# Experts phase: one switch table replaces two plan tables, and the second half of the first-layer weight cut moves to the GpSimd engine with its own semaphore

A Trainium2 kernel in raw Bass, reviewed for correctness before it was run.

## The reference

~~~python
import numpy as np
import jax
import jax.numpy as jnp
def _softmax(x, axis=-1):
    return jax.nn.softmax(x, axis=axis)
def _gelu(x):
    return jax.nn.gelu(x, approximate=True)
def _silu(x):
    return jax.nn.silu(x)
def _sigmoid(x):
    return jax.nn.sigmoid(x)
def _layernorm(x, axis=-1, eps=1e-05):
    m = jnp.mean(x, axis=axis, keepdims=True)
    v = jnp.var(x, axis=axis, keepdims=True)
    return (x - m) / jnp.sqrt(v + eps)
def _scatter_add(tgt, idx, src, axis=0):
    return tgt.at[idx].add(src)
def _segment_sum(src, seg, n):
    return jax.ops.segment_sum(src, seg, n)
kernel_name = 'mk_flamingo_gated_d1_seqx_r4_9675d2'
def setup_inputs(seed: int=0):
    np.random.seed(seed)
    _w = jnp.asarray
    def _rec_inputs():
        import jax
        import jax.numpy as jnp
        _rk = jax.random.key(seed)
        x = -0.0005146 + 1 * jax.random.normal(jax.random.fold_in(_rk, 1), (4, 1024, 256), jnp.float32)
        _lenS = 1024 - jax.random.randint(jax.random.fold_in(_rk, 7), (4,), 0, max(1, 1024 // 4) + 1, jnp.int32)
        _lenS2 = 64 - jax.random.randint(jax.random.fold_in(_rk, 8), (4,), 0, max(1, 64 // 4) + 1, jnp.int32)
        _ctx_768P = jax.random.normal(jax.random.fold_in(_rk, 11), (4, 16, 192), jnp.float32)
        _ctx_768c = jax.random.dirichlet(jax.random.fold_in(_rk, 511), 0.3 * jnp.ones((16,), jnp.float32), (4, 64))
        _ctx_768t = jnp.einsum('bsk,bkd->bsd', _ctx_768c, _ctx_768P)
        _ctx_768t = _ctx_768t * jax.lax.rsqrt(jnp.mean(jnp.square(_ctx_768t)) + 1e-12) * 0.953939
        ctx_768 = -0.00040386 + 0.999972 * (_ctx_768t + 0.3 * jax.random.normal(jax.random.fold_in(_rk, 611), (4, 64, 192), jnp.float32))
        _validS = jnp.arange(1024)[None, :] < _lenS[:, None]
        _validS2 = jnp.arange(64)[None, :] < _lenS2[:, None]
        _causal = jnp.tril(jnp.ones((1024, 1024), dtype=bool))
        mask_BxS2_bk0 = jnp.logical_not(jnp.broadcast_to(_validS2[:, :], (4, 64)))
        _g = jax.random.normal(jax.random.fold_in(_rk, 9001), (2, 1), jnp.float32)
        _g = jnp.sign(_g) * jnp.maximum(jnp.abs(_g), 1.0) + (_g == 0) * 1.0
        g_xattn = _g[0]
        g_ffn = _g[1]
        return (x, ctx_768, mask_BxS2_bk0, g_xattn, g_ffn)
    x, ctx_768, mask_BxS2_bk0, g_xattn, g_ffn = _rec_inputs()
    def _L0_xattn_setup():
        import jax, jax.numpy as jnp
        import numpy as np
        DIM_IN, DIM_LAT, DIM_HEAD = (192, 256, 64)
        INNER = max(DIM_LAT, DIM_IN)
        HEADS = INNER // DIM_HEAD
        SCALE = DIM_HEAD ** (-0.5)
        RMS_EPS = 1e-08
        LN_EPS = 1e-05
        def layernorm(x, g, b):
            mu = jnp.mean(x, axis=-1, keepdims=True)
            var = jnp.mean((x - mu) ** 2, axis=-1, keepdims=True)
            return (x - mu) * jax.lax.rsqrt(var + LN_EPS) * g + b
        def rmsnorm(x, gamma):
            norm = jnp.sqrt(jnp.sum(x * x, axis=-1, keepdims=True)) * x.shape[-1] ** (-0.5)
            return x / jnp.maximum(norm, RMS_EPS) * gamma
        key = jax.random.key(seed)
        ks = jax.random.split(key, 12)
        b, n, m = (4, 1024, 128)
        x = jax.random.normal(ks[0], (b, n, DIM_IN), jnp.float32)
        latents = jax.random.normal(ks[1], (b, m, DIM_LAT), jnp.float32)
        mask = jax.random.randint(ks[2], (b, n), 0, 2).astype(bool)
        s = lambda k, sh, fan: jax.random.normal(k, sh, jnp.float32) * fan ** (-0.5)
        return {'x': x, 'latents': latents, 'mask': mask, 'ln_x_g': jnp.ones((DIM_IN,), jnp.float32), 'ln_x_b': jnp.zeros((DIM_IN,), jnp.float32), 'ln_l_g': jnp.ones((DIM_LAT,), jnp.float32), 'ln_l_b': jnp.zeros((DIM_LAT,), jnp.float32), 'qn_g': jnp.ones((DIM_HEAD,), jnp.float32), 'kn_g': jnp.ones((DIM_HEAD,), jnp.float32), 'Wq': s(ks[3], (INNER, DIM_LAT), DIM_LAT), 'Wkv': s(ks[4], (2 * INNER, DIM_IN), DIM_IN), 'Wlkv': s(ks[5], (2 * INNER, DIM_LAT), DIM_LAT), 'Wo': s(ks[6], (DIM_LAT, INNER), INNER), 'bo': jnp.zeros((DIM_LAT,), jnp.float32)}
    _L0_xattn_all = _L0_xattn_setup()
    _L0_xattn_in = {k: v for k, v in _L0_xattn_all.items() if k in ('ln_x_g', 'ln_x_b', 'ln_l_g', 'ln_l_b', 'qn_g', 'kn_g', 'Wq', 'Wkv', 'Wlkv', 'Wo', 'bo')}
    del _L0_xattn_all
    def _L0_ffn_setup():
        import jax, jax.numpy as jnp
        import numpy as np
        EMBED_DIM = 256
        HIDDEN_DIM = 1024
        NUM_EXPERTS = 8
        TOP_K = 2
        key = jax.random.key(seed)
        ks = jax.random.split(key, 4)
        std1 = float(np.sqrt(2.0 / EMBED_DIM))
        std2 = float(np.sqrt(2.0 / HIDDEN_DIM))
        x = jax.random.normal(ks[0], (1, 512, EMBED_DIM), dtype=jnp.float32)
        w_router = jax.random.normal(ks[1], (EMBED_DIM, NUM_EXPERTS), dtype=jnp.float32) * 0.02
        w1 = jax.random.normal(ks[2], (NUM_EXPERTS, EMBED_DIM, HIDDEN_DIM), dtype=jnp.float32) * std1
        b1 = jnp.zeros((NUM_EXPERTS, HIDDEN_DIM), dtype=jnp.float32)
        w2 = jax.random.normal(ks[3], (NUM_EXPERTS, HIDDEN_DIM, EMBED_DIM), dtype=jnp.float32) * std2
        b2 = jnp.zeros((NUM_EXPERTS, EMBED_DIM), dtype=jnp.float32)
        return {'x': x, 'w_router': w_router, 'w1': w1, 'b1': b1, 'w2': w2, 'b2': b2}
    _L0_ffn_all = _L0_ffn_setup()
    _L0_ffn_in = {k: v for k, v in _L0_ffn_all.items() if k in ('w_router', 'w1', 'b1', 'w2', 'b2')}
    del _L0_ffn_all
    return {'x': x, 'ctx_768': ctx_768, 'mask_BxS2_bk0': mask_BxS2_bk0, 'g_xattn': g_xattn, 'g_ffn': g_ffn, 'L0_xattn_ln_x_g': _L0_xattn_in['ln_x_g'], 'L0_xattn_ln_x_b': _L0_xattn_in['ln_x_b'], 'L0_xattn_ln_l_g': _L0_xattn_in['ln_l_g'], 'L0_xattn_ln_l_b': _L0_xattn_in['ln_l_b'], 'L0_xattn_qn_g': _L0_xattn_in['qn_g'], 'L0_xattn_kn_g': _L0_xattn_in['kn_g'], 'L0_xattn_Wq': _L0_xattn_in['Wq'], 'L0_xattn_Wkv': _L0_xattn_in['Wkv'], 'L0_xattn_Wlkv': _L0_xattn_in['Wlkv'], 'L0_xattn_Wo': _L0_xattn_in['Wo'], 'L0_xattn_bo': _L0_xattn_in['bo'], 'L0_ffn_w_router': _L0_ffn_in['w_router'], 'L0_ffn_w1': _L0_ffn_in['w1'], 'L0_ffn_b1': _L0_ffn_in['b1'], 'L0_ffn_w2': _L0_ffn_in['w2'], 'L0_ffn_b2': _L0_ffn_in['b2']}
def reference(x, ctx_768, mask_BxS2_bk0, g_xattn, g_ffn, L0_xattn_ln_x_g, L0_xattn_ln_x_b, L0_xattn_ln_l_g, L0_xattn_ln_l_b, L0_xattn_qn_g, L0_xattn_kn_g, L0_xattn_Wq, L0_xattn_Wkv, L0_xattn_Wlkv, L0_xattn_Wo, L0_xattn_bo, L0_ffn_w_router, L0_ffn_w1, L0_ffn_b1, L0_ffn_w2, L0_ffn_b2):
    import jax
    import jax.numpy as jnp
    def _L0_xattn_ref(x, latents, mask, ln_x_g, ln_x_b, ln_l_g, ln_l_b, qn_g, kn_g, Wq, Wkv, Wlkv, Wo, bo):
        import jax, jax.numpy as jnp
        import numpy as np
        DIM_IN, DIM_LAT, DIM_HEAD = (192, 256, 64)
        INNER = max(DIM_LAT, DIM_IN)
        HEADS = INNER // DIM_HEAD
        SCALE = DIM_HEAD ** (-0.5)
        RMS_EPS = 1e-08
        LN_EPS = 1e-05
        def layernorm(x, g, b):
            mu = jnp.mean(x, axis=-1, keepdims=True)
            var = jnp.mean((x - mu) ** 2, axis=-1, keepdims=True)
            return (x - mu) * jax.lax.rsqrt(var + LN_EPS) * g + b
        def rmsnorm(x, gamma):
            norm = jnp.sqrt(jnp.sum(x * x, axis=-1, keepdims=True)) * x.shape[-1] ** (-0.5)
            return x / jnp.maximum(norm, RMS_EPS) * gamma
        b, n, _ = x.shape
        m = latents.shape[1]
        xn = layernorm(x, ln_x_g, ln_x_b)
        ln = layernorm(latents, ln_l_g, ln_l_b)
        q = ln @ Wq.T
        kv = jnp.concatenate([xn @ Wkv.T, ln @ Wlkv.T], axis=1)
        k, v = (kv[..., :INNER], kv[..., INNER:])
        split_heads = lambda t: t.reshape(t.shape[0], t.shape[1], HEADS, DIM_HEAD).transpose(0, 2, 1, 3)
        q, k, v = (split_heads(q), split_heads(k), split_heads(v))
        qn = rmsnorm(q, qn_g) * SCALE
        kn = rmsnorm(k, kn_g)
        attn = jnp.einsum('bhid,bhjd->bhij', qn, kn)
        full_mask = jnp.pad(mask, ((0, 0), (0, m)), constant_values=True)
        attn = jnp.where(full_mask[:, None, None, :], attn, -jnp.finfo(attn.dtype).max)
        attn = jax.nn.softmax(attn, axis=-1)
        out = jnp.einsum('bhij,bhjd->bhid', attn, v)
        out = out.transpose(0, 2, 1, 3).reshape(b, m, INNER)
        return out @ Wo.T + bo
    def _L0_ffn_ref(x, w_router, w1, b1, w2, b2):
        import jax, jax.numpy as jnp
        import numpy as np
        EMBED_DIM = 256
        HIDDEN_DIM = 1024
        NUM_EXPERTS = 8
        TOP_K = 2
        orig_shape = x.shape
        xf = x.reshape(-1, EMBED_DIM)
        logits = xf @ w_router
        probs = jax.nn.softmax(logits, axis=-1)
        topk_w, topk_idx = jax.lax.top_k(probs, TOP_K)
        mask = jax.nn.one_hot(topk_idx, NUM_EXPERTS, dtype=xf.dtype)
        weights = jnp.sum(topk_w[..., None] * mask, axis=1)
        h = jnp.einsum('te,ieh->tih', xf, w1) + b1
        h = jax.nn.gelu(h)
        out = jnp.einsum('tih,ihe->tie', h, w2) + b2
        out = jnp.sum(out * weights[..., None], axis=1)
        return out.reshape(orig_shape)
    x = x + jnp.tanh(g_xattn[0]) * _L0_xattn_ref(ctx_768, _layernorm(x, axis=-1), mask_BxS2_bk0, L0_xattn_ln_x_g, L0_xattn_ln_x_b, L0_xattn_ln_l_g, L0_xattn_ln_l_b, L0_xattn_qn_g, L0_xattn_kn_g, L0_xattn_Wq, L0_xattn_Wkv, L0_xattn_Wlkv, L0_xattn_Wo, L0_xattn_bo)
    x = x + jnp.tanh(g_ffn[0]) * _L0_ffn_ref(_layernorm(x, axis=-1), L0_ffn_w_router, L0_ffn_w1, L0_ffn_b1, L0_ffn_w2, L0_ffn_b2)
    return x
_drawn_inputs = setup_inputs
def setup_inputs(seed=0):
    import zlib
    import numpy as np
    out = dict(_drawn_inputs(seed))
    spreads = {'L0_xattn_ln_x_g': (1.0, 0.6),
     'L0_xattn_ln_x_b': (0.0, 0.764),
     'L0_xattn_ln_l_g': (1.0, 0.2),
     'L0_xattn_ln_l_b': (0.0, 0.1),
     'L0_xattn_qn_g': (1.0, 0.2),
     'L0_xattn_kn_g': (1.0, 0.2),
     'L0_xattn_bo': (0.0, 0.1),
     'L0_ffn_b1': (0.0, 0.347),
     'L0_ffn_b2': (0.0, 0.356)}
    factors = {'ctx_768': 2.919, 'L0_xattn_Wkv': 2.823}
    for name, (base, spread) in spreads.items():
        noise = np.random.default_rng([zlib.crc32(name.encode()), seed]).standard_normal(out[name].shape)
        drawn = base * np.exp(spread * noise) if base else spread * noise
        out[name] = jnp.asarray(drawn.astype(out[name].dtype))
    for name, factor in factors.items():
        out[name] = (out[name] * factor).astype(out[name].dtype)
    return out
~~~

## The kernel before

This version passed the check below.

Parts that the change does not touch are left out, as marked.

~~~python
from contextlib import ExitStack
import concourse.bass as bass
from concourse import mybir
F32 = mybir.dt.float32
F32R = mybir.dt.float32r
BF16 = mybir.dt.bfloat16
I32 = mybir.dt.int32
U8 = mybir.dt.uint8
ALU = mybir.AluOpType
ACT = mybir.ActivationFunctionType
AX = mybir.AxisListType.X
P = 128
def flamingo_gated_layer(nc, x, ctx_768, mask, g_xattn, g_ffn, ln_x_g, ln_x_b, ln_l_g, ln_l_b, qn_g, kn_g,
                         Wq, Wkv, Wlkv, Wo, bo, w_router, w1, b1, w2, b2, out):
    B, S, D = x.shape
    _, SC, DC = ctx_768.shape
    DH = qn_g.shape[0]
    H = Wq.shape[0] // DH
    NE = w_router.shape[1]
    HID = w1.shape[2]
    T = S // P
    NT = T + 1
    EC = D // P
    QK = 2 * H * DH
    HALF = S // 2
    HT = T // 2
    GROUPS_W = 6
    LATENT_GROUPS = 2 * EC
    GROUPS = LATENT_GROUPS + 2
    KT = NT
    NI = H * KT
    BLOCK = 32
    OUT_SLOTS = 3
    NP_RING = 3
    POOL_LO = (17, 19, 25, 27)
    AHEAD = 2
    EPS, RMS_EPS = 1e-5, 1e-8
    SCALE = float(DH) ** -0.5
    SAFE = 60.0
    TM = 256
    MH = TM // P
    NTOK = B * S
    REGION = NTOK + TM
    ROW = D + 2
    HC = HID // P
    NTILES = 2 * NTOK // TM + NE - 1
    routed = nc.dram_tensor("routed", (NE * REGION, ROW), F32).ap()
    total = nc.dram_tensor("total", (NTOK + TM, D), F32).ap()
    persistent = ExitStack()
    with persistent, nc.allow_non_contiguous_dma(reason="columns of parameters, a few bytes each"):
        pad_rows = persistent.enter_context(nc.sbuf_tensor("pad_rows", [P, MH, ROW], F32))
        pad_at = persistent.enter_context(nc.sbuf_tensor("pad_at", [P, NE], I32))
        tile_count = persistent.enter_context(nc.sbuf_tensor("tile_count", [P, 1], I32))
        tile_row = persistent.enter_context(nc.sbuf_tensor("tile_row", [P, NTILES], I32))
        tile_expert = persistent.enter_context(nc.sbuf_tensor("tile_expert", [P, NTILES], I32))
        tile_last = persistent.enter_context(nc.sbuf_tensor("tile_last", [P, NTILES], I32))
        b1_raw = persistent.enter_context(nc.sbuf_tensor("b1_raw", [P, HC], F32))
        b2_raw = persistent.enter_context(nc.sbuf_tensor("b2_raw", [P, D], F32))
        ident = persistent.enter_context(nc.sbuf_tensor("ident", [P, P], F32))
        xr = persistent.enter_context(nc.sbuf_tensor("xr", [P, T, D], F32))
        xn = persistent.enter_context(nc.sbuf_tensor("xn", [P, T, D], F32))
        Q1 = persistent.enter_context(nc.sbuf_tensor("Q1", [P, H, S], F32R))
        K1 = persistent.enter_context(nc.sbuf_tensor("K1", [P, H, S + P], F32R))
        flat = lambda a: a[:].rearrange("p a b -> p (a b)")
        w1_raw = flat(xr).rearrange("p (c h) -> p c h", c=EC)
        w2_raw = flat(xn).rearrange("p (c d) -> p c d", c=HC)
        w1_hi, w1_lo = (flat(Q1)[:, k * EC * HID:(k + 1) * EC * HID].rearrange("p (c h) -> p c h", c=EC) for k in range(2))
        w2_hi, w2_lo = (flat(K1)[:, k * HC * D:(k + 1) * HC * D].rearrange("p (c d) -> p c d", c=HC) for k in range(2))
        w1_parts = [tuple(w[:, :, k * HID // 2:(k + 1) * HID // 2] for w in (w1_raw, w1_hi, w1_lo)) for k in range(2)]
        w2_parts = [tuple(w[:, k * HC // 2:(k + 1) * HC // 2, :] for w in (w2_raw, w2_hi, w2_lo)) for k in range(2)]
        with ExitStack() as ctx:
            def sb(name, shape, dt=F32):
                return ctx.enter_context(nc.sbuf_tensor(name, shape, dt))
            def sem(name):
                return ctx.enter_context(nc.semaphore(name))
# ... lines 76 to 175 left out
            psS = [ctx.enter_context(nc.psum_tensor(f"psS{i}", [P, S], F32)) for i in range(2)]
            psO = [ctx.enter_context(nc.psum_tensor(f"psO{i}", [P, S], F32)) for i in range(2)]
# ... lines 178 to 248 left out
            NCONST = 16
            NPOOL = 17
            ROUTE = 21
            block = ctx.enter_context(nc.Block())
            def load_sequence(sp, b):
                sp.dma_start(xr[:], x[bass.ds(b, 1)].rearrange("a (t p) d -> p (a t) d", p=P)).then_inc(seq_loaded, 16)
                sp.dma_start(cr[:], ctx_768[bass.ds(b, 1)].rearrange("a s d -> (a s) d")).then_inc(seq_loaded, 16)
                sp.dma_start(mask_u8[:], mask[bass.ds(b, 1)].rearrange("a s -> s a")).then_inc(seq_loaded, 16)
            def store_tokens(sp, b):
                sp.wait_ge(x2_ready, b * T + T)
                sp.dma_start(total[bass.ds(b * S, S)].rearrange("(t p) d -> p t d", p=P), xb[:]).then_inc(x2_stored, 16)
            def value_slots(V, t, p):
                return V[0:p, t, :].rearrange("p (i s d) -> p i s d", i=H // 2, s=3)[:, :, 0:3:2, :]
            def halves(odd):
                return (slice(DH, P), slice(0, DH)) if odd else (slice(0, DH), slice(DH, P))
            def turned_heads(t, keep):
                ps, n = psS[t % 2], P if t < T else SC
                pairs = lambda c: ps[keep, c:c + H // 2 * n].rearrange("p (h n) -> p h n", h=H // 2)
                return pairs(0), pairs(H // 2 * P), slice(t * P, t * P + n)
            def wait_probabilities(eng, b, i):
                before = sum(k < i for k in POOL_LO)
                if i in POOL_LO:
                    eng.wait_ge(p_ready_pool, b * len(POOL_LO) + (before + 1))
                else:
                    eng.wait_ge(p_ready, b * (NI - len(POOL_LO)) + (i - before + 1))
            def probabilities_lo(eng, b, i):
                p = P if i % KT < T else SC
                eng.wait_ge(exp_done, b * NI + (i + 1))
                return eng.tensor_tensor(p_lo[i % NP_RING][0:p, :], p_f32[i % 2][0:p, :],
                                         p_hi[i % NP_RING][0:p, :].bitcast(F32), ALU.subtract)
            def normed_row(eng, b, t):
                if t == 0:
                    eng.wait_ge(rstd2_ready, b + 1)
                    eng.sem_inc(passed, 1)
                eng.tensor_scalar(rows[0][:, t, 0:D], xb[:, t, :], mv2[:, t, 0:1], rstd2[:, t:t + 1], ALU.subtract,
                                  ALU.mult).then_inc(y_ready, 1)
            def norm_group(g):
                if g >= LATENT_GROUPS:
# ... lines 287 to 311 left out
            def _(sp):
# ... lines 313 to 331 left out
                ):
                    sp.dma_start(dst, src).then_inc(consts_loaded, 16)
                sp.dma_start(b1_raw[:], b1[0].rearrange("(c p) -> p c", p=P)).then_inc(raw_loaded, 16)
                sp.dma_start(b2_raw[:], b2[0:1].to_broadcast([P, D])).then_inc(raw_loaded, 16)
                sp.wait_ge(zero_ready, 1)
                sp.dma_start(total[NTOK:NTOK + TM].rearrange("(t p) d -> p t d", p=P),
                             pad_rows[:, :, 0:D]).then_inc(dump_zeroed, 16)
                with sp.Fori(0, B - 1) as b:
                    sp.wait_ge(xn_ready, b * 3 + 3)
# ... lines 341 to 346 left out
                sp.wait_ge(xn_ready, B * 3)
                sp.dma_start(w1_raw, w1[0].rearrange("(c p) h -> p c h", p=P)).then_inc(raw_loaded, 16)
                store_tokens(sp, B - 1)
                sp.wait_ge(logits_done, B)
                sp.dma_start(w2_raw, w2[0].rearrange("(c p) d -> p c d", p=P)).then_inc(raw_loaded, 16)
                sp.wait_ge(pads_known, 1)
                for e in range(NE):
                    at = sp.value_load(pad_at[0:1, e:e + 1], min_val=0, max_val=NE * REGION - TM)
                    sp.dma_start(routed[bass.ds(at, TM)].rearrange("(m p) r -> p m r", p=P), pad_rows[:]).then_inc(pads_filled, 16)
                sp.wait_ge(pads_filled, 16 * NE)
                sp.wait_ge(x2_stored, 16 * B)
                sp.wait_ge(dump_zeroed, 16)
                sp.wait_ge(raw_loaded, 64)
            @block.gpsimd
            def _(pool):
# ... lines 362 to 369 left out
                for a, value in ((wst_c[:, :, DC:2 * P], 0.0), (cn[:, DC:2 * P], 0.0), (lc_hi[:, :, SC:P], 0.0), (lc_lo[:, :, SC:P], 0.0),
                                 (K1[:, :, S + SC:S + P], 0.0), (K2[:, :, S + SC:S + P], 0.0), (V_hi[:], 1.0), (V_lo[:], 0.0)):
                    pool.memset(a if a.dtype == F32 else a.bitcast(F32), value).then_inc(pool_const, 1)
                pool.iota(iota_i[:, 0:8], [[1, 8]], base=0, channel_multiplier=0).then_inc(iota_done, 1)
                pool.iota(iota_i[:, 8:16], [[P, 8]], base=0, channel_multiplier=1).then_inc(iota_done, 1)
# ... lines 375 to 544 left out
            def _(dve):
# ... lines 546 to 551 left out
                def norm_variance(b):
# ... lines 553 to 558 left out
                    dve.tensor_scalar(var_in[:, 0:T], mv[:, 0:T, 1], 1.0 + EPS, EPS * EPS, ALU.mult, ALU.add)
                    dve.tensor_scalar(var_in[0:SC, T:NT], mv[0:SC, T, 1:2], EPS, None, ALU.add).then_inc(var_ready, 1)
                def norm_rows(b, part):
                    if part == 0:
                        dve.wait_ge(rstd_ready, b + 1)
                        dve.tensor_scalar(cn[:, 0:DC], cr[:], mv[0:SC, T, 0:1], rstd[0:SC, T:NT], ALU.subtract,
                                          ALU.mult).then_inc(xn_ready, 1)
                    for t in range(part * HT, part * HT + HT):
                        ins = dve.tensor_scalar(xn[:, t, :], xr[:, t, :], mv[:, t, 0:1], rstd[:, t:t + 1], ALU.subtract, ALU.mult)
                    ins.then_inc(xn_ready, 1)
                NORM_STEPS = (17, 18, 19, 25, 27)
# ... lines 570 to 576 left out
                def mask_to_bias(b, first=False):
                    if not first:
                        dve.wait_ge(exp_done, b * NI)
                        dve.sem_inc(passed, 1)
                    dve.tensor_scalar(mask_bias[:], mask_u8[:], 3e38, -3e38, ALU.mult, ALU.add).then_inc(mask_cut, 1)
                    dve.wait_ge(mask_cut, b + 1)
                    dve.tensor_tensor(mask_bias[:], mask_bias[:], shift[0:SC, :], ALU.min).then_inc(mask_ready, 1)
                def norm_lo(b, g):
                    dve.wait_ge(ln_hi_ready, b * GROUPS + (g + 1))
                    src, hi, lo = norm_group(g)
                    dve.tensor_tensor(lo, src, hi.bitcast(F32), ALU.subtract).then_inc(ln_ready, 1)
                def front(b, with_last):
                    def mean_squares(t):
# ... lines 590 to 593 left out
                        dve.tensor_reduce(ss[0:p, t % 2, 0:n], sq[0:p, t % 2, 0:n * DH].rearrange("p (h d) -> p h d", d=DH),
                                          AX, ALU.add).then_inc(ss_ready, 1)
                        dve.wait_ge(ss_ready, b * NT + (t + 1))
                        dve.tensor_scalar(ssm[0:p, t % 2, 0:n], ss[0:p, t % 2, 0:n], 1.0 / DH, RMS_EPS * RMS_EPS, ALU.mult,
                                          ALU.max).then_inc(ssm_ready, 1)
                        v0 = QK if t < T else H * DH
                        dve.tensor_tensor(value_slots(V_lo, t, p),
                                          psO[t % 2][0:p, v0:v0 + H * DH].rearrange("p (i s d) -> p i s d", i=H // 2, s=2),
                                          value_slots(V_hi, t, p).bitcast(F32), ALU.subtract).then_inc(v_ready, 1)
                    def scale_heads(t):
                        p, n = (P, 8) if t < T else (SC, H)
# ... lines 605 to 638 left out
                def attention(b, between):
# ... lines 640 to 649 left out
                    def quotients(h, n):
# ... lines 651 to 656 left out
                        dve.tensor_tensor(attf[v0:v0 + DH, h // 2, cols], psO[h % 2][v0:v0 + DH, cols], den[v0:v0 + DH, cols],
                                          ALU.mult).then_inc(o_read, 1)
                    def attention_lo(c, n):
                        cols = slice(n * HALF, (n + 1) * HALF)
                        dve.wait_ge(att_hi_ready, b * 2 * EC + (2 * c + n + 1))
                        dve.tensor_tensor(att_lo[:, c, cols], attf[:, c, cols], att_hi[:, c, cols].bitcast(F32),
                                          ALU.subtract).then_inc(att_ready, 1)
                    for i in range(NI):
                        if i not in POOL_LO:
# ... lines 666 to 680 left out
                def residual(b, t):
# ... lines 682 to 684 left out
                    dve.scalar_tensor_tensor(out=xb[:, t, :], in0=out_psum(t), scalar=gate[:, 0:1], in1=xb[:, t, :],
                                             op0=ALU.mult, op1=ALU.add).then_inc(x2_ready, 1)
                def second_stats(b, t):
                    dve.wait_ge(x2_ready, b * T + (t + 1))
                    dve.bn_stats(st2[:, t, :], xb[:, t, :]).then_inc(st2_ready, 1)
                def second_variance(b):
# ... lines 691 to 695 left out
                    dve.wait_ge(mv2_ready, b + 1)
                    dve.tensor_scalar(var2[:], mv2[:, :, 1], EPS, None, ALU.add).then_inc(var2_ready, 1)
                wide = lambda a: a.unsqueeze(2).to_broadcast([P, T, NE])
                experts = expert_id[:].unsqueeze(1).to_broadcast([P, T, NE])
# ... lines 700 to 729 left out
                def router_rows(b):
                    then_step = stepper(b, 17)
                    dve.tensor_tensor(chosen[:].rearrange("p (t e) -> p t e", t=T), hot[:, 0], hot[:, 1],
                                      ALU.add).then_inc(chosen_ready, 1)
                    for k in range(2):
                        dve.tensor_scalar(rows[k][:, :, D:D + 1].rearrange("p t a -> p (t a)"), token_id[:], 0.0, None, ALU.add)
# ... lines 736 to 739 left out
                def router_slots(b):
                    then_step = stepper(b, 18)
                    dve.wait_ge(rank_done, b + 1)
                    for t in range(T):
                        dve.tensor_tensor(base[:, t + 1, :], base[:, t, :], psO[1][:, HALF + t * NE:HALF + (t + 1) * NE],
                                          ALU.add).then_inc(base_ready, 1)
                        dve.wait_ge(base_ready, b * (T + 2) + (t + 1))
                    then_step(dve.tensor_tensor(slot[:], psO[1][:, 0:T * NE].rearrange("p (t e) -> p t e", t=T), base[:, 0:T, :], ALU.add))
                    then_step(dve.tensor_tensor(slot[:], slot[:], region0[:].unsqueeze(1).to_broadcast([P, T, NE]), ALU.add))
                    then_step(dve.tensor_tensor(slot_hot[:], hot[:], slot[:].unsqueeze(1).to_broadcast([P, 2, T, NE]), ALU.mult))
                    dve.tensor_reduce(slot_f[:], slot_hot[:], AX, ALU.add).then_inc(base_ready, 1)
                    dve.wait_ge(base_ready, b * (T + 2) + T + 1)
                    dve.tensor_copy(base[:, 0, :], base[:, T, :]).then_inc(base_ready, 1)
# ... lines 753 to 769 left out
                dve.tensor_copy(tile_id[:], tile_i[:])
                dve.tensor_scalar(region0[:], iota_i[:, 0:8], float(REGION), None, ALU.mult).then_inc(dve_const, 1)
                for g, (src, hi, lo) in enumerate(weight_groups()):
                    dve.wait_ge(w_hi_ready, g + 1)
                    dve.tensor_tensor(lo, src, hi.bitcast(F32), ALU.subtract).then_inc(w_ready, 1)
                norm_part(0, 3)
                norm_part(0, 4)
                dve.wait_ge(consts_loaded, 16 * NCONST)
                dve.tensor_tensor(qg_row[:], qg_row[:], kg_row[:], ALU.mult).then_inc(dve_const, 1)
                dve.scalar_tensor_tensor(out=gqk[:], in0=qg[:], scalar=SCALE, in1=kg[:], op0=ALU.mult,
                                         op1=ALU.mult).then_inc(dve_const, 1)
                dve.wait_ge(dve_const, 2)
                dve.tensor_reduce(shift[:], qg_row[:], AX, ALU.max, apply_absolute_value=True).then_inc(dve_const, 1)
                dve.wait_ge(gate_ready, 1)
                dve.tensor_scalar(tbo[:], bo_row[:], gate[:, 0:1], None, ALU.mult).then_inc(dve_const, 1)
                dve.wait_ge(dve_const, 4)
                dve.tensor_scalar(shift[:], shift[:], -SCALE * DH, SAFE, ALU.mult, ALU.add).then_inc(dve_const, 1)
                dve.wait_ge(dve_const, 6)
                dve.tensor_scalar(shift[:], shift[:], 0.0, None, ALU.min).then_inc(dve_const, 1)
# ... lines 789 to 791 left out
                dve.tensor_scalar(pad_rows[:, :, D:D + 1].rearrange("p m a -> p (m a)"), iota_i[:, 8:8 + MH],
                                  float(NTOK), None, ALU.add).then_inc(dve_const, 1)
                mask_to_bias(0, first=True)
                for g in range(LATENT_GROUPS):
# ... lines 796 to 832 left out
                plan_step = [0]
                def then_plan(ins):
                    plan_step[0] += 1
                    ins.then_inc(plan_ready, 1)
# ... lines 837 to 839 left out
                count = base[:, 0, :]
                dve.tensor_tensor(pad_at[:], count, region0[:], ALU.add).then_inc(pads_known, 1)
                then_plan(dve.tensor_scalar(tiles_i[:], count, float(TM - 1), None, ALU.add))
                then_plan(dve.tensor_scalar(tiles_i[:], tiles_i[:], TM.bit_length() - 1, None, ALU.arith_shift_right))
# ... lines 844 to 846 left out
                for e in range(1, NE):
                    then_plan(dve.tensor_tensor(ends[:, e:e + 1], ends[:, e - 1:e], tiles[:, e:e + 1], ALU.add))
                then_plan(dve.tensor_tensor(begun[:], wide_e(tile_id[:]), wide_t(ends[:]), ALU.is_ge))
                then_plan(dve.tensor_tensor(jumped[:], begun[:], wide_t(jump[:]), ALU.mult))
                then_plan(dve.tensor_reduce(row_f[:], jumped[:], AX, ALU.add))
                then_plan(dve.scalar_tensor_tensor(out=row_f[:], in0=tile_id[:], scalar=float(TM), in1=row_f[:], op0=ALU.mult,
                                                   op1=ALU.add))
                dve.tensor_copy(tile_row[:], row_f[:])
                dve.tensor_reduce(expert_f[:], begun[:, :, 0:NE - 1], AX, ALU.add)
                then_plan(dve.tensor_scalar(tile_id[:], tile_id[:], 1.0, None, ALU.add))
                then_plan(dve.tensor_tensor(begun[:], wide_e(tile_id[:]), wide_t(ends[:]), ALU.is_equal))
                then_plan(dve.tensor_reduce(last_f[:], begun[:, :, 0:NE - 1], AX, ALU.add))
                dve.tensor_copy(tile_expert[:], expert_f[:])
                dve.tensor_copy(tile_count[:], ends[:, NE - 1:NE])
                then_plan(dve.tensor_copy(tile_last[:], last_f[:]))
                for k, (raw, hi, lo) in enumerate(w1_parts + w2_parts):
                    dve.wait_ge(first_hi_ready, k + 1)
                    dve.tensor_tensor(lo, raw, hi.bitcast(F32), ALU.subtract).then_inc(first_cut, 1)
            @block.tensor
            def _(pe):
                pe.wait_ge(ident_ready, 2)
                pe.wait_ge(pool_const, NPOOL)
                pe.wait_ge(weights_loaded, 64)
                rows_qk = [wst_q[:, 0], wst_q[:, 1], wst_l[:, 0], wst_l[:, 1]]
                rows_v = [wst_l[:, 2], wst_l[:, 3]]
                turned = [(psS[0], c * HALF + j * P, rows_qk[j][:, c * P:(c + 1) * P], c) for c in range(EC) for j in range(4)]
                turned += [(psS[1], c * D + j * P, rows_v[j][:, c * P:(c + 1) * P], 2) for c in range(EC) for j in range(2)]
# ... lines 874 to 895 left out
                def front(b, with_router):
                    def turn_context():
# ... lines 898 to 901 left out
                        for c in range(2):
                            pe.transpose(psS[0][:, c * HALF:c * HALF + SC], cn[:, c * P:(c + 1) * P], ident[0:SC, 0:SC]).then_inc(xT_done, 1)
                    def project(t):
                        if t in (0, HT, T):
# ... lines 906 to 1016 left out
                attention(0, False)
                with pe.Fori(1, B) as b:
                    turn_latents(b)
                    project_out(b - 1)
                    front(b, True)
                    attention(b, True)
                project_out(B - 1)
                for hb in range(2):
                    pe.wait_ge(x2_ready, B * T)
                    turn_rows(B - 1, hb)
                logits(B - 1)
                ranks(B - 1)
        experts_phase(nc, (tile_count, tile_row, tile_expert, tile_last), pad_rows, ident,
                      (b1_raw, b2_raw, w1_raw, w2_raw), ((w1_hi, w1_lo), (w2_hi, w2_lo)), (w1_parts, w2_parts),
                      w1, b1, w2, b2, routed, total, out)
def experts_phase(nc, plan, pad_rows, ident, raw, cut_weights, parts, w1, b1, w2, b2, routed, total, out):
    NE, D, HID = w1.shape
    EC, HC = D // P, HID // P
    MH, ROW = pad_rows.shape[1:]
    TM = MH * P
    REGION = routed.shape[0] // NE
    NTOK = REGION - TM
    NQ = HC // 2
    tile_count, tile_row, tile_expert, tile_last = plan
    b1_raw, b2_raw, w1_raw, w2_raw = raw
    w1_parts, w2_parts = parts
    (w1_hi, w1_lo), (w2_hi, w2_lo) = cut_weights
    NTILES = tile_row.shape[1]
    with ExitStack() as ctx:
        def sb(name, shape, dt=F32):
            return ctx.enter_context(nc.sbuf_tensor(name, shape, dt))
        def sem(name):
            return ctx.enter_context(nc.semaphore(name))
        b1_col = sb("b1_col", [P, HC])
        b2_row = sb("b2_row", [P, D])
        xrow = sb("xrow", [P, MH, ROW])
# ... lines 1053 to 1062 left out
        psH = [ctx.enter_context(nc.psum_tensor(f"psH{i}", [P, 2 * TM], F32)) for i in range(NQ)]
        psX = ctx.enter_context(nc.psum_tensor("psX", [P, EC, TM], F32))
        psY = [ctx.enter_context(nc.psum_tensor(f"psY{i}", [P, 512], F32)) for i in range(MH)]
        x_loaded = sem("x_loaded")
        xT_done = sem("xT_done2")
        meta_taken = sem("meta_taken")
        meta_moved = sem("meta_moved")
        xT_hi_ready = sem("xT_hi_ready")
        xT_ready = sem("xT_ready")
        raw_loaded = sem("raw_loaded2")
        w_hi_ready = sem("w_hi_ready2")
        w1_ready = sem("w1_ready")
        w2_ready = sem("w2_ready")
        w_cut = sem("w_cut")
        b1_taken = sem("b1_taken")
        h_done = sem("h_done")
        gelu_done = sem("gelu_done")
        g_hi_ready = sem("g_hi_ready")
        g_ready = sem("g_ready")
        y_done = sem("y_done")
        y_read = sem("y_read")
        y_ready = sem("y_ready2")
        added = sem("added")
        rows_free = sem("rows_free")
        out_stored = sem("out_stored")
        passed = sem("passed2")
        PARTS = len(w1_parts) + len(w2_parts)
        def is_last(eng, t):
            return eng.value_load(tile_last[0:1, bass.ds(t, 1)], min_val=0, max_val=1) > 0
        def count_of(eng):
            return eng.value_load(tile_count[0:1, 0:1], min_val=1, max_val=NTILES)
        def expert_of(eng, t):
            return eng.value_load(tile_expert[0:1, bass.ds(t, 1)], min_val=0, max_val=NE - 1)
        block = ctx.enter_context(nc.Block())
        @block.sync
        def _(sp):
            def load(t):
                row = sp.value_load(tile_row[0:1, bass.ds(t, 1)], min_val=0, max_val=NE * REGION - TM)
                sp.wait_ge(xT_done, t + 1)
                sp.wait_ge(meta_taken, t + 1)
                sp.dma_start(xrow[:], routed[bass.ds(row, TM)].rearrange("(m p) r -> p m r", p=P)).then_inc(x_loaded, 16)
            load(0)
            tiles = count_of(sp)
            with sp.Fori(1, NTILES) as t, sp.If(t < tiles):
                load(t)
            sp.wait_ge(x_loaded, tiles * 16)
            sp.sem_inc(passed, 1)
            sp.wait_ge(added, tiles * 32)
            sp.dma_start(out.rearrange("b s d -> (b s) d"), total[0:NTOK]).then_inc(out_stored, 16)
            sp.wait_ge(out_stored, 16)
        @block.gpsimd
        def _(pool):
            pool.sem_inc(rows_free, 1)
            def load_expert(e):
                pool.dma_start(w1_raw, w1[bass.ds(e, 1)].rearrange("a (c p) h -> p (a c) h", p=P)).then_inc(raw_loaded, 16)
                pool.dma_start(w2_raw, w2[bass.ds(e, 1)].rearrange("a (c p) d -> p (a c) d", p=P)).then_inc(raw_loaded, 16)
                pool.dma_start(b1_raw[:], b1[bass.ds(e, 1)].rearrange("a (c p) -> p (a c)", p=P)).then_inc(raw_loaded, 16)
                pool.dma_start(b2_raw[:], b2[bass.ds(e, 1)].to_broadcast([P, D])).then_inc(raw_loaded, 16)
            pool.wait_ge(w_cut, 1)
            pool.wait_ge(b1_taken, 1)
            pool.wait_ge(x_loaded, 16)
            load_expert(1)
            tiles = count_of(pool)
            with pool.Fori(0, NTILES) as t, pool.If(t < tiles):
                pool.wait_ge(y_ready, t + 1)
                pool.sem_inc(passed, 1)
                for m in range(MH):
                    pool.indirect_dma_start(total, bass.IndirectOffsetOnAxis(ap=token_i[:, m:m + 1], axis=0), y_out[:, m, :],
                                            None, bounds_check=NTOK + TM - 1, compute_op=ALU.add).then_inc(added, 16)
                pool.wait_ge(added, t * 32 + 32)
                pool.sem_inc(rows_free, 1)
                with pool.If(is_last(pool, t)):
                    e = expert_of(pool, t)
                    with pool.If(e < NE - 2):
                        pool.wait_ge(w_cut, e + 2)
                        pool.wait_ge(b1_taken, e + 2)
                        pool.sem_inc(passed, 1)
                        load_expert(nc.s_assert_within(e + 2, 0, NE - 1, skip_runtime_bounds_check_because="the If around it holds it"))
        @block.scalar
        def _(act):
            act.sem_inc(gelu_done, HC)
            def turned_hi(t):
                act.wait_ge(xT_done, t + 2)
                act.activation(xT_hi[:], psX[:], ACT.Copy).then_inc(xT_hi_ready, 1)
            act.activation(b1_col[:], b1_raw[:], ACT.Copy).then_inc(b1_taken, 1)
            turned_hi(0)
            act.wait_ge(b1_taken, 1)
            tiles = count_of(act)
            with act.Fori(0, NTILES) as t, act.If(t < tiles):
                last, e = is_last(act, t), expert_of(act, t)
                for c in range(HC):
                    q = c // 2
                    if c % 2 == 0:
                        act.wait_ge(h_done, t * HC + (c + 2))
                        act.wait_ge(g_ready, t * NQ + (q - 1 + NQ))
                    act.activation(g32[:, q % 2, (c % 2) * TM:(c % 2 + 1) * TM], psH[q][:, (c % 2) * TM:(c % 2 + 1) * TM],
                                   ACT.Gelu_apprx_tanh, bias=b1_col[:, c:c + 1]).then_inc(gelu_done, 1)
                with act.If(t + 1 < tiles):
                    turned_hi(t + 1)
                with act.If(last):
                    act.wait_ge(raw_loaded, e * 64 + 64)
                    for raw, hi, _ in w1_parts:
                        act.activation(hi, raw, ACT.Copy).then_inc(w_hi_ready, 1)
                    act.wait_ge(gelu_done, t * HC + 2 * HC)
                    act.sem_inc(passed, 1)
                    act.activation(b1_col[:], b1_raw[:], ACT.Copy).then_inc(b1_taken, 1)
                    act.wait_ge(y_done, t * MH + MH)
                    for raw, hi, _ in w2_parts:
                        act.activation(hi, raw, ACT.Copy).then_inc(w_hi_ready, 1)
                    act.wait_ge(b1_taken, e + 2)
                    act.sem_inc(passed, 1)
        @block.vector
        def _(dve):
            dve.sem_inc(meta_taken, 1)
            dve.sem_inc(g_ready, NQ)
            dve.sem_inc(y_read, 1)
            def turned_lo(t):
                dve.wait_ge(xT_hi_ready, t + 1)
                dve.tensor_tensor(xT_lo[:], psX[:], xT_hi[:].bitcast(F32), ALU.subtract).then_inc(xT_ready, 1)
            def take_meta(t):
                dve.wait_ge(x_loaded, t * 16 + 16)
                dve.tensor_copy(meta_next[:], xrow[:, :, D:ROW]).then_inc(meta_taken, 1)
            def cut(parts, first, ready):
                for k, (raw, hi, lo) in enumerate(parts):
                    dve.wait_ge(w_hi_ready, first + (k + 1))
                    dve.tensor_tensor(lo, raw, hi.bitcast(F32), ALU.subtract).then_inc(ready, 1)
            def results(t):
                for m in range(MH):
                    dve.wait_ge(y_done, t * MH + (m + 1))
                    ins = dve.tensor_tensor(y1[:, m, :], psY[m][:, 0:D], b2_row[:], ALU.add)
                ins.then_inc(y_read, 1)
                dve.wait_ge(rows_free, t + 1)
                dve.tensor_copy(token_i[:], meta_now[:, :, 0])
                dve.wait_ge(y_read, t + 2)
                for m in range(MH):
                    ins = dve.tensor_scalar(y_out[:, m, :], y1[:, m, :], meta_now[:, m, 1:2], None, ALU.mult)
                ins.then_inc(y_ready, 1)
            dve.sem_inc(w1_ready, 2)
            dve.sem_inc(w2_ready, 2)
            dve.tensor_copy(b2_row[:], b2_raw[:]).then_inc(w_cut, 1)
            turned_lo(0)
            take_meta(0)
            dve.wait_ge(w_cut, 1)
            tiles = count_of(dve)
            with dve.Fori(0, NTILES) as t, dve.If(t < tiles):
                last, e = is_last(dve, t), expert_of(dve, t)
                for q in range(NQ):
                    dve.wait_ge(gelu_done, t * HC + (2 * q + 2 + HC))
                    g = g32[:, q % 2, :].rearrange("p (c n) -> p c n", c=2)
                    dve.tensor_copy(g_hi[:, 2 * q:2 * q + 2, :], g).then_inc(g_hi_ready, 1)
                    dve.wait_ge(g_hi_ready, t * NQ + (q + 1))
                    dve.tensor_tensor(g_lo[:, 2 * q:2 * q + 2, :], g, g_hi[:, 2 * q:2 * q + 2, :].bitcast(F32),
                                      ALU.subtract).then_inc(g_ready, 1)
                dve.wait_ge(meta_taken, t + 2)
                dve.tensor_copy(meta_now[:], meta_next[:]).then_inc(meta_moved, 1)
                dve.wait_ge(meta_moved, t + 1)
                dve.sem_inc(passed, 1)
                with dve.If(t + 1 < tiles):
                    turned_lo(t + 1)
                    take_meta(t + 1)
                with dve.If(last):
                    cut(w1_parts, e * PARTS, w1_ready)
                    results(t)
                    cut(w2_parts, e * PARTS + len(w1_parts), w2_ready)
                    dve.tensor_copy(b2_row[:], b2_raw[:]).then_inc(w_cut, 1)
                    dve.wait_ge(w_cut, e + 2)
                    dve.sem_inc(passed, 1)
                with dve.Else():
                    dve.sem_inc(w1_ready, 2)
                    dve.sem_inc(w2_ready, 2)
                    results(t)
        @block.tensor
        def _(pe):
            pe.sem_inc(xT_done, 1)
            def turn(t):
                pe.wait_ge(x_loaded, t * 16 + 16)
                for c in range(EC):
                    for m in range(MH):
                        ins = pe.transpose(psX[:, c, m * P:(m + 1) * P], xrow[:, m, c * P:(c + 1) * P], ident[:])
                ins.then_inc(xT_done, 1)
            def first_layer(t):
                pe.wait_ge(xT_ready, t + 1)
                for c in range(HC):
                    q = c // 2
                    if c % (HC // 2) == 0:
                        pe.wait_ge(w1_ready, t * 2 + (c // (HC // 2) + 1))
                    if c % 2 == 0:
                        pe.wait_ge(gelu_done, t * HC + (2 * q + 2))
                    o = psH[q][:, (c % 2) * TM:(c % 2 + 1) * TM]
                    f = slice(c * P, (c + 1) * P)
                    parts = [p for k in range(EC) for p in ((w1_hi[:, k, f], xT_hi[:, k, :]), (w1_hi[:, k, f], xT_lo[:, k, :]),
                                                            (w1_lo[:, k, f], xT_hi[:, k, :]))]
                    for n, (l, r) in enumerate(parts):
                        ins = pe.matmul(o, l, r, start=(n == 0), stop=(n == len(parts) - 1))
                    ins.then_inc(h_done, 1)
            def second_layer(t):
                pe.wait_ge(y_read, t + 1)
                for q in range(NQ):
                    if q % (NQ // 2) == 0:
                        pe.wait_ge(w2_ready, t * 2 + (q // (NQ // 2) + 1))
                    pe.wait_ge(g_ready, t * NQ + (q + 1 + NQ))
                    for m in range(MH):
# ... lines 1265 to 1278 left out
_INS = ['x', 'ctx_768', 'mask_BxS2_bk0', 'g_xattn', 'g_ffn', 'L0_xattn_ln_x_g', 'L0_xattn_ln_x_b', 'L0_xattn_ln_l_g',
        'L0_xattn_ln_l_b', 'L0_xattn_qn_g', 'L0_xattn_kn_g', 'L0_xattn_Wq', 'L0_xattn_Wkv', 'L0_xattn_Wlkv', 'L0_xattn_Wo',
        'L0_xattn_bo', 'L0_ffn_w_router', 'L0_ffn_w1', 'L0_ffn_b1', 'L0_ffn_w2', 'L0_ffn_b2']
def kernel(**inputs):
# ... lines 1283 to 1287 left out
    for name in _INS:
        a = np.ascontiguousarray(inputs[name])
        arrays[f"in_{name}"] = a
        args.append(nc.dram_tensor(f"in_{name}", a.shape, mybir.dt.from_np(a.dtype), kind="ExternalInput").ap())
    shape = inputs["x"].shape
    out = nc.dram_tensor("out", shape, F32, kind="ExternalOutput").ap()
# ... lines 1294 to 1297 left out
~~~

## The change

The plan now stores one integer per tile: the next expert's number where the tile is an expert's last, and zero elsewhere. Engines therefore load one register instead of two. At an expert switch the low part of the second half of w1 is computed on GpSimd, in parallel with the Vector engine's cut of the first half. The tensor engine waits for the two halves on separate semaphores. The b2 copy moves ahead of the w2 cut, and the reload of raw weights waits for both cutting engines.

~~~diff
--- before.py
+++ after.py
@@ -51,10 +51,9 @@
         pad_rows = persistent.enter_context(nc.sbuf_tensor("pad_rows", [P, MH, ROW], F32))
         pad_at = persistent.enter_context(nc.sbuf_tensor("pad_at", [P, NE], I32))
         tile_count = persistent.enter_context(nc.sbuf_tensor("tile_count", [P, 1], I32))
         tile_row = persistent.enter_context(nc.sbuf_tensor("tile_row", [P, NTILES], I32))
-        tile_expert = persistent.enter_context(nc.sbuf_tensor("tile_expert", [P, NTILES], I32))
-        tile_last = persistent.enter_context(nc.sbuf_tensor("tile_last", [P, NTILES], I32))
+        tile_switch = persistent.enter_context(nc.sbuf_tensor("tile_switch", [P, NTILES], I32))
         b1_raw = persistent.enter_context(nc.sbuf_tensor("b1_raw", [P, HC], F32))
         b2_raw = persistent.enter_context(nc.sbuf_tensor("b2_raw", [P, D], F32))
         ident = persistent.enter_context(nc.sbuf_tensor("ident", [P, P], F32))
         xr = persistent.enter_context(nc.sbuf_tensor("xr", [P, T, D], F32))
@@ -855,11 +854,11 @@
                 dve.tensor_reduce(expert_f[:], begun[:, :, 0:NE - 1], AX, ALU.add)
                 then_plan(dve.tensor_scalar(tile_id[:], tile_id[:], 1.0, None, ALU.add))
                 then_plan(dve.tensor_tensor(begun[:], wide_e(tile_id[:]), wide_t(ends[:]), ALU.is_equal))
                 then_plan(dve.tensor_reduce(last_f[:], begun[:, :, 0:NE - 1], AX, ALU.add))
-                dve.tensor_copy(tile_expert[:], expert_f[:])
                 dve.tensor_copy(tile_count[:], ends[:, NE - 1:NE])
-                then_plan(dve.tensor_copy(tile_last[:], last_f[:]))
+                then_plan(dve.scalar_tensor_tensor(out=tile_switch[:], in0=expert_f[:], scalar=1.0, in1=last_f[:], op0=ALU.add,
+                                                   op1=ALU.mult))
                 for k, (raw, hi, lo) in enumerate(w1_parts + w2_parts):
                     dve.wait_ge(first_hi_ready, k + 1)
                     dve.tensor_tensor(lo, raw, hi.bitcast(F32), ALU.subtract).then_inc(first_cut, 1)
             @block.tensor
@@ -1025,9 +1024,9 @@
                     pe.wait_ge(x2_ready, B * T)
                     turn_rows(B - 1, hb)
                 logits(B - 1)
                 ranks(B - 1)
-        experts_phase(nc, (tile_count, tile_row, tile_expert, tile_last), pad_rows, ident,
+        experts_phase(nc, (tile_count, tile_row, tile_switch), pad_rows, ident,
                       (b1_raw, b2_raw, w1_raw, w2_raw), ((w1_hi, w1_lo), (w2_hi, w2_lo)), (w1_parts, w2_parts),
                       w1, b1, w2, b2, routed, total, out)
 def experts_phase(nc, plan, pad_rows, ident, raw, cut_weights, parts, w1, b1, w2, b2, routed, total, out):
     NE, D, HID = w1.shape
@@ -1036,9 +1035,9 @@
     TM = MH * P
     REGION = routed.shape[0] // NE
     NTOK = REGION - TM
     NQ = HC // 2
-    tile_count, tile_row, tile_expert, tile_last = plan
+    tile_count, tile_row, tile_switch = plan
     b1_raw, b2_raw, w1_raw, w2_raw = raw
     w1_parts, w2_parts = parts
     (w1_hi, w1_lo), (w2_hi, w2_lo) = cut_weights
     NTILES = tile_row.shape[1]
@@ -1071,8 +1070,9 @@
         xT_ready = sem("xT_ready")
         raw_loaded = sem("raw_loaded2")
         w_hi_ready = sem("w_hi_ready2")
         w1_ready = sem("w1_ready")
+        w1_pool_ready = sem("w1_pool_ready")
         w2_ready = sem("w2_ready")
         w_cut = sem("w_cut")
         b1_taken = sem("b1_taken")
         h_done = sem("h_done")
@@ -1086,14 +1086,12 @@
         rows_free = sem("rows_free")
         out_stored = sem("out_stored")
         passed = sem("passed2")
         PARTS = len(w1_parts) + len(w2_parts)
-        def is_last(eng, t):
-            return eng.value_load(tile_last[0:1, bass.ds(t, 1)], min_val=0, max_val=1) > 0
+        def next_expert(eng, t):
+            return eng.value_load(tile_switch[0:1, bass.ds(t, 1)], min_val=0, max_val=NE - 1)
         def count_of(eng):
             return eng.value_load(tile_count[0:1, 0:1], min_val=1, max_val=NTILES)
-        def expert_of(eng, t):
-            return eng.value_load(tile_expert[0:1, bass.ds(t, 1)], min_val=0, max_val=NE - 1)
         block = ctx.enter_context(nc.Block())
         @block.sync
         def _(sp):
             def load(t):
@@ -1112,8 +1110,9 @@
             sp.wait_ge(out_stored, 16)
         @block.gpsimd
         def _(pool):
             pool.sem_inc(rows_free, 1)
+            pool.sem_inc(w1_pool_ready, 1)
             def load_expert(e):
                 pool.dma_start(w1_raw, w1[bass.ds(e, 1)].rearrange("a (c p) h -> p (a c) h", p=P)).then_inc(raw_loaded, 16)
                 pool.dma_start(w2_raw, w2[bass.ds(e, 1)].rearrange("a (c p) d -> p (a c) d", p=P)).then_inc(raw_loaded, 16)
                 pool.dma_start(b1_raw[:], b1[bass.ds(e, 1)].rearrange("a (c p) -> p (a c)", p=P)).then_inc(raw_loaded, 16)
@@ -1123,34 +1122,44 @@
             pool.wait_ge(x_loaded, 16)
             load_expert(1)
             tiles = count_of(pool)
             with pool.Fori(0, NTILES) as t, pool.If(t < tiles):
+                expert = next_expert(pool, t)
+                with pool.If(expert > 0):
+                    pool.wait_ge(w_hi_ready, expert * PARTS + len(w1_parts))
+                    raw, hi, lo = w1_parts[1]
+                    pool.tensor_tensor(lo, raw, hi.bitcast(F32), ALU.subtract).then_inc(w1_pool_ready, 1)
+                with pool.Else():
+                    pool.wait_ge(h_done, t * HC + HC)
+                    pool.sem_inc(w1_pool_ready, 1)
                 pool.wait_ge(y_ready, t + 1)
                 pool.sem_inc(passed, 1)
                 for m in range(MH):
                     pool.indirect_dma_start(total, bass.IndirectOffsetOnAxis(ap=token_i[:, m:m + 1], axis=0), y_out[:, m, :],
                                             None, bounds_check=NTOK + TM - 1, compute_op=ALU.add).then_inc(added, 16)
                 pool.wait_ge(added, t * 32 + 32)
                 pool.sem_inc(rows_free, 1)
-                with pool.If(is_last(pool, t)):
-                    e = expert_of(pool, t)
-                    with pool.If(e < NE - 2):
-                        pool.wait_ge(w_cut, e + 2)
-                        pool.wait_ge(b1_taken, e + 2)
+                with pool.If(expert > 0):
+                    with pool.If(expert < NE - 1):
+                        pool.wait_ge(w1_pool_ready, t + 2)
+                        pool.wait_ge(w2_ready, t * 2 + 4)
                         pool.sem_inc(passed, 1)
-                        load_expert(nc.s_assert_within(e + 2, 0, NE - 1, skip_runtime_bounds_check_because="the If around it holds it"))
+                        pool.wait_ge(w_cut, expert + 1)
+                        pool.wait_ge(b1_taken, expert + 1)
+                        pool.sem_inc(passed, 1)
+                        load_expert(nc.s_assert_within(expert + 1, 0, NE - 1, skip_runtime_bounds_check_because="the If around it holds it"))
         @block.scalar
         def _(act):
             act.sem_inc(gelu_done, HC)
+            act.sem_inc(w_hi_ready, PARTS)
             def turned_hi(t):
                 act.wait_ge(xT_done, t + 2)
                 act.activation(xT_hi[:], psX[:], ACT.Copy).then_inc(xT_hi_ready, 1)
             act.activation(b1_col[:], b1_raw[:], ACT.Copy).then_inc(b1_taken, 1)
             turned_hi(0)
             act.wait_ge(b1_taken, 1)
             tiles = count_of(act)
             with act.Fori(0, NTILES) as t, act.If(t < tiles):
-                last, e = is_last(act, t), expert_of(act, t)
                 for c in range(HC):
                     q = c // 2
                     if c % 2 == 0:
                         act.wait_ge(h_done, t * HC + (c + 2))
@@ -1158,19 +1167,20 @@
                     act.activation(g32[:, q % 2, (c % 2) * TM:(c % 2 + 1) * TM], psH[q][:, (c % 2) * TM:(c % 2 + 1) * TM],
                                    ACT.Gelu_apprx_tanh, bias=b1_col[:, c:c + 1]).then_inc(gelu_done, 1)
                 with act.If(t + 1 < tiles):
                     turned_hi(t + 1)
-                with act.If(last):
-                    act.wait_ge(raw_loaded, e * 64 + 64)
+                expert = next_expert(act, t)
+                with act.If(expert > 0):
+                    act.wait_ge(raw_loaded, expert * 64)
                     for raw, hi, _ in w1_parts:
                         act.activation(hi, raw, ACT.Copy).then_inc(w_hi_ready, 1)
                     act.wait_ge(gelu_done, t * HC + 2 * HC)
                     act.sem_inc(passed, 1)
                     act.activation(b1_col[:], b1_raw[:], ACT.Copy).then_inc(b1_taken, 1)
                     act.wait_ge(y_done, t * MH + MH)
                     for raw, hi, _ in w2_parts:
                         act.activation(hi, raw, ACT.Copy).then_inc(w_hi_ready, 1)
-                    act.wait_ge(b1_taken, e + 2)
+                    act.wait_ge(b1_taken, expert + 1)
                     act.sem_inc(passed, 1)
         @block.vector
         def _(dve):
             dve.sem_inc(meta_taken, 1)
@@ -1196,17 +1206,16 @@
                 dve.wait_ge(y_read, t + 2)
                 for m in range(MH):
                     ins = dve.tensor_scalar(y_out[:, m, :], y1[:, m, :], meta_now[:, m, 1:2], None, ALU.mult)
                 ins.then_inc(y_ready, 1)
-            dve.sem_inc(w1_ready, 2)
+            dve.sem_inc(w1_ready, 1)
             dve.sem_inc(w2_ready, 2)
             dve.tensor_copy(b2_row[:], b2_raw[:]).then_inc(w_cut, 1)
             turned_lo(0)
             take_meta(0)
             dve.wait_ge(w_cut, 1)
             tiles = count_of(dve)
             with dve.Fori(0, NTILES) as t, dve.If(t < tiles):
-                last, e = is_last(dve, t), expert_of(dve, t)
                 for q in range(NQ):
                     dve.wait_ge(gelu_done, t * HC + (2 * q + 2 + HC))
                     g = g32[:, q % 2, :].rearrange("p (c n) -> p c n", c=2)
                     dve.tensor_copy(g_hi[:, 2 * q:2 * q + 2, :], g).then_inc(g_hi_ready, 1)
@@ -1219,17 +1228,18 @@
                 dve.sem_inc(passed, 1)
                 with dve.If(t + 1 < tiles):
                     turned_lo(t + 1)
                     take_meta(t + 1)
-                with dve.If(last):
-                    cut(w1_parts, e * PARTS, w1_ready)
+                expert = next_expert(dve, t)
+                with dve.If(expert > 0):
+                    cut(w1_parts[0:1], expert * PARTS, w1_ready)
                     results(t)
-                    cut(w2_parts, e * PARTS + len(w1_parts), w2_ready)
                     dve.tensor_copy(b2_row[:], b2_raw[:]).then_inc(w_cut, 1)
-                    dve.wait_ge(w_cut, e + 2)
+                    cut(w2_parts, expert * PARTS + len(w1_parts), w2_ready)
+                    dve.wait_ge(w_cut, expert + 1)
                     dve.sem_inc(passed, 1)
                 with dve.Else():
-                    dve.sem_inc(w1_ready, 2)
+                    dve.sem_inc(w1_ready, 1)
                     dve.sem_inc(w2_ready, 2)
                     results(t)
         @block.tensor
         def _(pe):
@@ -1244,9 +1254,9 @@
                 pe.wait_ge(xT_ready, t + 1)
                 for c in range(HC):
                     q = c // 2
                     if c % (HC // 2) == 0:
-                        pe.wait_ge(w1_ready, t * 2 + (c // (HC // 2) + 1))
+                        pe.wait_ge(w1_pool_ready if c else w1_ready, t + 1)
                     if c % 2 == 0:
                         pe.wait_ge(gelu_done, t * HC + (2 * q + 2))
                     o = psH[q][:, (c % 2) * TM:(c % 2 + 1) * TM]
                     f = slice(c * P, (c + 1) * P)
~~~

## The check

The check is the build for the chip, then a run in the instruction-level simulator with its race detector on. The run must end, and the outputs must be finite and agree with the reference within bounds. The ways it can end:

A. it passes
B. a data race: two accesses to the same memory (SBUF, PSUM or DRAM) that nothing orders, a PSUM bank conflict among them
C. a semaphore race: a wait that different increments can meet, or an increment or clear that is not ordered with a wait and can change what the wait sees
D. deadlock or hang: instructions wait on each other for ever, whether the build finds the cycle, the simulator stops, or the run times out
E. NaN or inf turns up in an output or on the way
F. wrong values: finite, but they differ from the reference by more than the check allows
G. a read of memory that was never written or still holds another tile's data, or an access out of bounds
H. the build refuses the kernel: no space, an operand or instruction that the hardware rules do not allow, or a check of the builder such as low-precision accumulation
I. the chip stops the program with an error

## The review, before the run

The shapes used are HC = 8, NQ = 4, PARTS = 4 and at most 39 tiles.

**Switch table.** `(expert_f + 1) * last_f` gives e+1 on the last tile of experts 0 to 6 and 0 elsewhere, which fits `max_val=NE - 1`. `last_f` is waited for through `then_plan`. `expert_f` was produced earlier, and the old code read it at the same place. Float operands written to an I32 output already occur with `pad_at`. The final `then_plan` also covers `tile_count`.

**w_hi_ready.** ScalarE adds 4 first, so the marks for expert n are 4n+1 to 4n+4. DVE waits for 4n+1, 4n+3 and 4n+4, and Pool waits for 4n+2. The old marks were 4(n-1)+k, so the offset is consistent. `raw_loaded` at 64n and `b1_taken` and `w_cut` at n+1 equal the old e-based values.

**w1_lo second half, a new writer.**
- Pool overwrites it after `w_hi_ready` reaches 4n+2. ScalarE got there only after `h_done >= t*HC + 8`, so PE has finished first_layer(t).
- PE reads it for c ≥ 4 after `w1_pool_ready >= t + 1`. That count starts at 1 and gains one per Pool trip in either branch.
- Columns c = 0..3 cover exactly the first 512, which belong to DVE and `w1_ready`. That count also starts at 1 and gains one per trip.
- The halves interleave in memory but share no bytes. The old version already let PE read half 0 while DVE wrote half 1.

**Sequencer increment against completion increment.** An early `pool.sem_inc(w1_pool_ready, 1)` on trip t+1 could stand in for an unfinished subtract of trip t. The Else branch closes this with `pool.wait_ge(h_done, t * HC + HC)`. first_layer(t+1) cannot finish before PE has seen t+2. The Else increment of `w1_ready` on DVE follows the `gelu_done` waits, which give the same order.

**The b2 copy ahead of the w2 cut.** This deserves the least trust, because `w_cut` no longer means that DVE is done with every raw buffer.
- Reading `b2_raw` is safe: DVE has passed `w_hi_ready` 4n+1, which ScalarE raised after all four loads.
- Overwriting `b2_row` is safe: `results(t)` waited for `y_read >= t + 2`.
- The next read of `b2_row` follows `dve.wait_ge(w_cut, expert + 1)`.
- Reloading `w2_raw` needs the cuts finished. Pool adds `w2_ready >= 2t + 4`; the initial 2 plus 2 per trip gives exactly 2t+4 after trip t.
- DVE's cut of w1 half 0 comes earlier on the same in-order engine. Pool's own read is covered by `w1_pool_ready >= t + 2`.
- The w2 cuts may still be in flight when DVE enters trip t+1. Its Else `sem_inc(w2_ready, 2)` comes after waits on `g_hi_ready`, raised by later DVE instructions, so it cannot come before the cuts' increments. In that order, overshoot of the `>=` wait does no harm.

**Deadlock.** Pool now gates PE, so cycles were searched for.
- Pool's subtract in trip t needs ScalarE's w1 copies. Those need first_layer(t), the gelus, turn(t+1) and an earlier reload, and none of these needs Pool's scatter of trip t.
- first_layer(t+1) needs the start of Pool trip t, hence the end of trip t-1. That needs results(t-1) and, at a switch, the w2 cut after second_layer(t-1). PE issues this without waiting for Pool trip t.
- The last tile has switch 0, so nothing waits for a missing load.

**Hardware rules.** The Pool subtract touches SBUF only, as the Trainium skill's GPSIMD Engine Reference requires. `probabilities_lo` already has the same operation form with an engine parameter. Sharing a port with DVE costs time only.

**Numerics.** The same fp32 subtraction runs on another engine, with the same output buffer and dtype.

**Left-out lines.** A remaining use of `tile_last` or `expert_of` there would fail the build. The PE code shown uses neither.

Chances: A 83%, B 4%, C 4%, D 4%, E 0.5%, F 1.5%, G 0.5%, H 2%, I 0.5%.

Forecast: A

## The result

The version passed the check.

## An earlier try

An earlier version of this change failed with a semaphore race:

~~~text
SemaphoreRace: Pool (I-4520) increments semaphore 180:w1_pool_ready from 31 to 32 and is not ordered after PE (I-4907)'s wait for it >= 31, which can be met by Pool (I-4518) (incremented it to 31) and also by this update: on hardware the wait may pass after either.
~~~

From that version to this one:

~~~diff
--- before.py
+++ after.py
@@ -1123,18 +1123,19 @@
             load_expert(1)
             tiles = count_of(pool)
             with pool.Fori(0, NTILES) as t, pool.If(t < tiles):
                 expert = next_expert(pool, t)
                 with pool.If(expert > 0):
                     pool.wait_ge(w_hi_ready, expert * PARTS + len(w1_parts))
                     raw, hi, lo = w1_parts[1]
                     pool.tensor_tensor(lo, raw, hi.bitcast(F32), ALU.subtract).then_inc(w1_pool_ready, 1)
                 with pool.Else():
+                    pool.wait_ge(h_done, t * HC + HC)
                     pool.sem_inc(w1_pool_ready, 1)
                 pool.wait_ge(y_ready, t + 1)
                 pool.sem_inc(passed, 1)
                 for m in range(MH):
                     pool.indirect_dma_start(total, bass.IndirectOffsetOnAxis(ap=token_i[:, m:m + 1], axis=0), y_out[:, m, :],
                                             None, bounds_check=NTOK + TM - 1, compute_op=ALU.add).then_inc(added, 16)
                 pool.wait_ge(added, t * 32 + 32)
                 pool.sem_inc(rows_free, 1)
                 with pool.If(expert > 0):
~~~

## Why

**The two ways to raise `w1_pool_ready`.** This is where the earlier try failed. The count starts at 1 and Pool trip t takes it from t+1 to t+2. So 30 to 31 belongs to trip 29 and 31 to 32 to trip 30. The named PE wait for >= 31 is `pe.wait_ge(w1_pool_ready if c else w1_ready, t + 1)` in `first_layer(30)`.

The two branches raise the count in different ways. The If raises it when the subtract completes. The Else raises it from the sequencer with `pool.sem_inc(w1_pool_ready, 1)`. The Trainium skill's PSUM page says that a sequencer instruction waits only for earlier ones to be dispatched, so its increment is no sign of completion. Without the added line, and where Pool does not itself wait for its subtract, an Else increment could make up the count of 31 while the subtract of the trip before was still writing `w1_lo`.

The line that mends it is `pool.wait_ge(h_done, t * HC + HC)`. For trip 30 it asks for 248. `h_done` grows by 8 per tile, and the last increments of `first_layer(30)` follow its wait at c = 4 in PE's program order. So PE has passed its wait before Pool can raise the count again, and only the increment to 31 can meet that wait.

The If branch needed no such line. Its `wait_ge(w_hi_ready, ...)` follows ScalarE's w1 copies, which follow all gelus of tile t and hence `h_done >= t * HC + HC`.

**Why only late trips may have shown it.** The message gives two different instruction numbers, and the loop body has one increment in each branch. If numbers follow code order, the lower is the subtract and the higher the Else. At most switches Pool later executes `pool.wait_ge(w1_pool_ready, t + 2)`, which waits for its own subtract. That wait sits under `with pool.If(expert < NE - 1)`, so the switch to expert 7 lacks it. This fits a report at 31 and 32 out of at most 39 tiles, but the message does not print the branch or the expert.

**Reloading the raw weights.** The b2 copy now precedes the w2 cut, so `w_cut` no longer covers DVE's reads of `w2_raw`. `pool.wait_ge(w2_ready, t * 2 + 4)` does: 2 at the start and 2 per trip give 2t+4 after trip t. Pool's own read of `w1_raw` is covered by `w1_pool_ready >= t + 2`. DVE's cut of the first half comes earlier on the same in-order engine. Without the `w2_ready` wait, the DMA could overwrite `w2_raw` under the cut (not run).

**Offset of `w_hi_ready`.** ScalarE adds `PARTS` first, so expert n's marks are 4n+1 to 4n+4. DVE waits for 4n+1, 4n+3 and 4n+4, and Pool for 4n+2. Without the initial `act.sem_inc(w_hi_ready, PARTS)` the first switch would wait for 5 where that switch's four copies raise the count only to 4, and Pool's and DVE's later marks would be too high (not run).

**No cycle.** The added wait in Pool trip t needs `first_layer(t)`, which needs the increment of Pool trip t-1. That increment stands earlier in Pool's order, so Pool does not wait for itself.

**Switch value.** If each expert has at least one tile, `(expert_f + 1) * last_f` is at most 7, and it is zero on the last expert's tiles, because `last_f` is summed over `0:NE - 1`.

**Not settled.** No run removes any other guard. Whether an Else following an Else would also have been reported without the new line is not shown.

## On a chip

The Pool subtract and DVE's operations with two SBUF inputs share a read interface to SBUF, so they may block each other; by the skill's SBUF page the one that issues second waits until the first finishes. That GpSimd's write of the float32r low part equals DVE's bit for bit on silicon rests on nothing shown.

## The review in hindsight

The forecast was right. The deciding step was the paragraph on sequencer against completion increments: it named the hazard, an early `sem_inc` standing in for an unfinished subtract, and closed it with `pool.wait_ge(h_done, t * HC + HC)`. The earlier try lacked exactly that line and failed on that semaphore.

The review gave its least trust to the b2 copy and `w_cut`, while the earlier failure came at the `w1_pool_ready` handoff; no run compares the two places. The review did not notice that Pool's own wait for its subtract stands inside `with pool.If(expert < NE - 1)`, so the last switch depends on the `h_done` wait alone.

## What to carry to other kernels

When one branch raises a semaphore on an instruction's completion and the other from the sequencer, check each pair of neighbouring trips: the second increment must not be able to come before the first one's instruction completes. Ordering it after the consumer's wait for the first is one way; here a wait on something the consumer does after that wait, the matmuls' own semaphore, gives this order. Check the last case of a guarded branch separately, since a wait that seems to cover every switch may be skipped there.
